# A change to a kernel

A Trainium2 kernel in Tile for eight cores. Each change is traced through the code before it is run; then its result is given, and at the end why.

## The inputs

From the reference program:

~~~python
kernel_name = 'mk_adaln_d1_jaxref_r4_916952'
~~~

The reference program's inputs, by name, type and shape, before any split over the cores:

~~~text
L0_attn_x: bfloat16 [2, 2048, 256]
L0_attn_ln1_w: bfloat16 [256]
L0_attn_ln1_b: bfloat16 [256]
L0_attn_q_w: bfloat16 [64, 256]
L0_attn_q_b: bfloat16 [64]
L0_attn_k_w: bfloat16 [64, 256]
L0_attn_k_b: bfloat16 [64]
L0_attn_v_w: bfloat16 [256, 256]
L0_attn_v_b: bfloat16 [256]
L0_attn_o_w: bfloat16 [256, 256]
L0_attn_o_b: bfloat16 [256]
L0_attn_ln2_w: bfloat16 [256]
L0_attn_ln2_b: bfloat16 [256]
L0_attn_f1_w: bfloat16 [1024, 256]
L0_attn_f1_b: bfloat16 [1024]
L0_attn_f2_w: bfloat16 [256, 1024]
L0_attn_f2_b: bfloat16 [256]
L0_ffn_gate_w: bfloat16 [8, 256]
L0_ffn_w1: bfloat16 [8, 1024, 256]
L0_ffn_b1: bfloat16 [8, 1024]
L0_ffn_w2: bfloat16 [8, 256, 1024]
L0_ffn_b2: bfloat16 [8, 256]
L0_c: bfloat16 [2, 256]
L0_wmod: bfloat16 [256, 1536]
~~~

## The kernel

This version passes the check below. Parts that the changes do not touch are left out, as marked.

~~~python
# ... lines 1 to 3 stand in the diff
F32 = mybir.dt.float32
I32 = mybir.dt.int32
U32 = mybir.dt.uint32
ALU = mybir.AluOpType
ACT = mybir.ActivationFunctionType
ENG = mybir.EngineType
ALL = ("core_a", "core_b", "hbm")
SHARE = {
    "w1n": ("raw", 4), "f1n": ("raw", 4), "ys": ("raw", 4), "f2n": ("raw", 4), "w2n": ("raw", 4),
# ... lines 13 to 26 left out
def kernel(tc, ins, outs):
    nc = tc.nc
    V, S, G, T = nc.vector, nc.scalar, nc.gpsimd, nc.tensor
    out = outs[0]
    def a(n):
# ... lines 32 to 48 stand in the diff
        V.memset(ones[:], 1.0)
        for y in yls:
            V.memset(y[:], 0.0)
        idb = tl([128, 128], BF, "idb")
        G.affine_select(out=idb[:], in_=ones[:], pattern=[[-1, 128]], compare_op=ALU.is_equal, fill=0.0, base=0, channel_multiplier=1)
        crow = tl([2, 128], BF, "crow")
        x = tl([128, 4, 256], BF, "x")
        xv = a("x")[0].rearrange("(i p) d -> p i d", p=128)
# ... lines 57 to 61 left out
        w1n = tl([128, 8, 256], BF, "w1n")
        f1n = tl([128, 8, 256], BF, "f1n")
        f2n = tl([128, 2, 1024], BF, "f2n")
        w2n = tl([128, 2, 1024], BF, "w2n")
        rows = tl([1, 2, 256], BF, "rows")
        gwn = tl([8, 256], BF, "gwn")
# ... lines 68 to 97 stand in the diff
        va = tl([128, 4, 260], BF, "va")
        G.memset(va[:, :, 256:260], 1.0)
        onesf = tl([128, 128], F32, "onesf")
        G.memset(onesf[:], 1.0)
        idf = tl([128, 128], F32, "idf")
        G.affine_select(out=idf[:], in_=onesf[:], pattern=[[-1, 128]], compare_op=ALU.is_equal, fill=0.0, base=0, channel_multiplier=1)
        mask = tl([128, 3, 128], BF, "mask")
# ... lines 105 to 122 left out
        G.affine_select(out=ust[:], in_=ones[:], pattern=[[1, 128]], compare_op=ALU.is_gt, fill=0.0, base=0, channel_multiplier=-1)
# ... lines 124 to 137 left out
        ) as cc:
            def stats(src, tiles, name):
                n = len(tiles)
                st = tl([128, n, 6], F32, name + "st")
                mv = tl([128, n, 2], F32, name + "mv")
                for j, i in enumerate(tiles):
                    V.bn_stats(st[:, j, :], src[:, i, :])
                for j in range(n):
                    V.bn_aggr(mv[:, j, :], st[:, j, :])
                return mv
            def rstd_sqrt(mv, name):
                n = mv.shape[1]
                sd = tl([128, n], F32, name + "sd")
                S.activation(sd[:], mv[:, :, 1], ACT.Sqrt, bias=eps[:])
                r = tl([128, n], F32, name + "r")
                V.reciprocal(out=r[:], in_=sd[:])
                return r, sd
            def rstd_newton(E, mv, name):
# ... lines 156 to 166 stand in the diff
                    E.scalar_tensor_tensor(out=c[:], in0=s[:], scalar=-0.5, in1=v[:], op0=ALU.mult, op1=ALU.mult)
                    y2 = tl([128, n], F32, f"{name}y{it + 1}")
# ... lines 169 to 253 stand in the diff
            wqk = tl([128, 2, 128], BF, "wqk")
            S.copy(wqk[:], wqp[:])
            wop = pt([128, 2, 256], BF, "wop")
            for k in range(2):
                for o in range(2):
# ... lines 259 to 287 stand in the diff
                    for k in range(2):
# ... lines 289 to 329 stand in the diff
            cc.wait_inc(cc.sems[2], 16, acquire=[w1all[1][:]])
            cc.wait_inc(cc.sems[3], 16, acquire=[w2all[:]])
            mcp = pt([128, 8], F32, "mcp")
            for j, c0 in enumerate((512, 640, 1280, 1408, 768, 896, 1024, 1152)):
# ... lines 334 to 336 left out
            lo = tl([128, 4], F32, "lo")
            V.tensor_scalar(out=lo[:], in0=mcp[:, 0:4], scalar1=-0.25, scalar2=None, op0=ALU.min)
            hi = tl([128, 4], F32, "hi")
            V.tensor_scalar(out=hi[:], in0=mcp[:, 0:4], scalar1=0.25, scalar2=None, op0=ALU.max)
# ... lines 341 to 353 stand in the diff
            gap = pt([128, 256], F32, "gap")
            for k in range(2):
# ... lines 356 to 401 stand in the diff
            pf = tl([128, 257], BF, "pf")
# ... lines 403 to 413 stand in the diff
                q = qkT[R, 0, j * 128 : j * 128 + 128]
                np_ = pt([128, 257], F32, "nump")
                T.matmul(np_[:], sT[hf][:, j * 128 : j * 128 + 128], va[:, hf * 2, 0:257], start=True, stop=False)
                if j:
                    T.matmul(np_[:], sT[hf][:, 256:384], va[:, i, 0:257], start=False, stop=False)
# ... lines 419 to 436 stand in the diff
                G.tensor_tensor(out=pre[:, i, :], in0=pre[:, i, :], in1=xb[:, i, :], op=ALU.add)
            x2 = tl([128, 4, 256], F32, "x2")
            n3 = tl([128, 4, 256], BF, "n3")
            xf = tl([128, 2, 2, 2, 128], F32, "xf")
            lg = tl([128, 4, 8], F32, "lg")
            mx = tl([128, 4, 8], F32, "mx")
# ... lines 443 to 485 stand in the diff
                    in0=iota8[:].unsqueeze(1).unsqueeze(1).to_broadcast([128, 2, 2, 8]),
# ... lines 487 to 493 stand in the diff
            T.matmul(rflat[:, 0:4, :], ust[:], mflat, start=True, stop=False, skip_group_check=True)
            for i in range(4):
                T.matmul(rflat[:, i + 1 : 5, :], ones[:], mflat[:, i : i + 1, :].to_broadcast([128, 4 - i, 16]), start=False, stop=False, skip_group_check=True)
                T.matmul(rkp[:, :, 1, :], ones[:], m12[:, i, 0:1, :].to_broadcast([128, 5, 8]), start=False, stop=(i == 3), skip_group_check=True)
            vals = tl([128, 4, 8], I32, "vals")
            V.tensor_scalar(out=vals[:, 0, :], in0=rkp[:, 4, 1, :], scalar1=1.0, scalar2=None, op0=ALU.max)
            rk2 = tl([128, 4, 2, 8], F32, "rk2")
# ... lines 501 to 506 stand in the diff
            tot = tl([128, 2, 8], F32, "tot")
            V.tensor_copy(tot[:], rkp[:, 4, :, :])
# ... lines 509 to 512 left out
            WHY = "sums of 0/1 masks over this core's 512 tokens, each token choosing two different experts"
            shp = {}
            regv = {}
            for eng, nm, et in ((T, "t", ENG.PE), (V, "v", ENG.DVE), (S, "s", ENG.Activation)):
                _, cv = nc.values_load_multi_w_load_instructions(vals[0:1, 0, :], engines=[et], min_val=1, max_val=512, skip_runtime_bounds_check_because=WHY)
# ... lines 518 to 521 left out
            cmp_ = tl([128, 2, 2, 1024], BF, "cmp")
            cT = [tl([128, 4, 512], BF, f"cT{c}") for c in range(2)]
            posr = tl([128, 2, 512], F16, "posr")
            dl = tl([128, 4], F32, "dl")
# ... lines 526 to 530 left out
            def onehot(e):
                pes[e] = pe = tl([128, 4, 512], BF, "pe")
                for i in range(4):
                    V.tensor_scalar(out=sr(pe[:, i, :], "v", e), in0=sr(iota1[:], "v", e), scalar1=rk[:, i, e : e + 1], scalar2=None, op0=ALU.is_equal)
            def gather(e):
                xes[e] = xe = tl([128, 2, 512], BF, "xe", bufs=2)
                for d in range(2):
                    px = pt([128, 512], F32, "px")
                    for i in range(4):
                        T.matmul(sr(px[:], "t", e), n3[:, i, d * 128 : d * 128 + 128], sr(pes[e][:, i, :], "t", e), start=(i == 0), stop=(i == 3))
                    if d == 0:
                        V.tensor_scalar(out=sr(xe[:, d, :], "v", e), in0=sr(px[:], "v", e), scalar1=cb1[:, d : d + 1], scalar2=sb_[:, d : d + 1], op0=ALU.mult, op1=ALU.add)
                    else:
                        S.activation(sr(xe[:, d, :], "s", e), sr(px[:], "s", e), ACT.Identity, bias=sb_[:, d : d + 1], scale=cb1[:, d : d + 1])
            def hidden(e, t):
# ... lines 546 to 551 left out
                b = vc[:, e * 8 + t : e * 8 + t + 1]
                if t % 2 == 0:
                    V.tensor_scalar(out=sr(hs[:, t, :], "v", e), in0=sr(ph[:], "v", e), scalar1=b, scalar2=0.0, op0=ALU.add, op1=ALU.max)
                else:
                    S.activation(sr(hs[:, t, :], "s", e), sr(ph[:], "s", e), ACT.Relu, bias=b)
# ... lines 557 to 563 stand in the diff
                if j % 4 == 3:
                    S.activation(sr(yls[e % 2][:, d, 0:512], "s", e), sr(py[:], "s", e), ACT.Identity, bias=gb2[:, e, d : d + 1], scale=gb[:, d : d + 1])
            def compact(e):
                yl = yls[e % 2]
                V.tensor_copy(cmp_[:, 0, :, bass.ds(base[8 + e], 512)], yl[:, :, 0:512])
                V.tensor_copy(cmp_[:, 1, :, bass.ds(base[16 + e], 512)], yl[:, :, bass.ds(base[e], 512)])
            def combiner(j):
                V.tensor_scalar(out=cT[j % 2][:, j // 2, :], in0=posr[:, j % 2, :], scalar1=slotid[:, j // 2 : j // 2 + 1], scalar2=None, op0=ALU.is_equal)
            def positions():
# ... lines 573 to 578 left out
                V.tensor_tensor(out=pm[:], in0=rkp[:, 0:4, :, :], in1=off[:].unsqueeze(1).to_broadcast([128, 4, 2, 8]), op=ALU.add)
                V.tensor_tensor(out=dl[:], in0=mx[:, :, 1], in1=mx[:, :, 0], op=ALU.subtract)
                V.tensor_tensor(out=pm[:], in0=pm[:], in1=m12[:], op=ALU.mult)
# ... lines 582 to 628 stand in the diff
                    for s in range(4):
                        T.matmul(ab[c][:], cT[c][:, s, i * 128 : i * 128 + 128], ys[:, c, s, :], start=(s == 0), stop=(s == 3))
                o1 = tl([128, 256], F32, "o1", bufs=2)
                V.scalar_tensor_tensor(out=o1[:], in0=ab[0][:], scalar=g12[:, 0, i : i + 1], in1=x2[:, i, :], op0=ALU.mult, op1=ALU.add)
# ... lines 633 to 639 left out
~~~

## The check

Each version is built for the chip and then run in the instruction-level simulator with its race detector on. The run must end, and the outputs must be finite and agree with the reference within bounds. A version can fail by a data race, a semaphore race, a deadlock, NaN or inf, wrong values, a read of memory that it has not written, or a refusal by the build. The simulator fills memory that was never written with NaN and refuses most reads of bytes that still belong to an earlier tile. Tile gives a tile its slot at its first write; tiles of one tag take their slots in the order in which the code first writes them, while other ready work may be reordered; a deadlock over slots is found when the kernel is built.

## Change 1, to the kernel above

~~~diff
--- before.py
+++ after.py
@@ -1,3 +1,4 @@
+from contextlib import ExitStack
 from concourse import bass, mybir
 BF = mybir.dt.bfloat16
 F16 = mybir.dt.float16
@@ -32,17 +33,20 @@
         return ins["L0_attn_" + n]
     def f(n):
         return ins["L0_ffn_" + n]
-    with tc.sbuf_pool(name="sb", bufs=1) as sb, tc.psum_pool(name="ps", bufs=1) as pp:
+    with tc.sbuf_pool(name="sb", bufs=1) as sb, tc.psum_pool(name="ps", bufs=1) as pp, ExitStack() as es:
         def tl(shape, dt, name, bufs=1):
             tag, bufs = SHARE.get(name, (name, bufs))
             return sb.tile(shape, dt, name=name, tag=tag, bufs=bufs)
-        def pt(shape, dt, name, tag="ps", bufs=6):
+        def pt(shape, dt, name, tag="ps", bufs=5):
             return pp.tile(shape, dt, name=name, tag=tag, bufs=bufs)
         eps = tl([128, 1], F32, "eps")
         V.memset(eps[:], 1e-5)
+        one = tl([128, 1], F32, "one")
+        V.memset(one[:], 1.0)
         warm = tl([128, 1], F32, "warm")
         S.activation(warm[:], eps[:], ACT.Tanh)
         yls = [tl([128, 2, 1024], BF, f"yl{j}") for j in range(2)]
+        va8 = tl([8, 128], BF, "va8")
         vr = tl([128, 128], BF, "vr")
         V.memset(vr[:], 0.0)
         ones = tl([128, 128], BF, "ones")
@@ -68,30 +72,30 @@
         L = nc.sync.dma_start
         L(out=x[:, 0:2, :], in_=xv[:, 0:2, :])
         L(out=crow[:], in_=ins["L0_c"][:, :].rearrange("o (k p) -> (o k) p", p=128))
+        L(out=x[:, 2:4, :], in_=xv[:, 2:4, :])
         L(out=wmod[:, :, 0:512], in_=wm[:, :, 0:512])
-        L(out=x[:, 2:4, :], in_=xv[:, 2:4, :])
         L(out=w1n[:], in_=f("w1")[0].rearrange("(h p) d -> p h d", p=128))
         L(out=qkn[0:64, :], in_=a("q_w")[:, :])
         L(out=qkn[64:128, :], in_=a("k_w")[:, :])
         L(out=won[:], in_=a("o_w").rearrange("(k p) d -> p k d", p=128))
         L(out=wvn[:], in_=a("v_w").rearrange("(k p) d -> p k d", p=128))
         L(out=wmod[:, :, 512:1536], in_=wm[:, :, 512:1536])
+        L(out=w2n[:], in_=f("w2")[0].rearrange("(k p) h -> p k h", p=128))
         L(out=f1n[:], in_=a("f1_w").rearrange("(h p) d -> p h d", p=128))
         L(out=f2n[:], in_=a("f2_w").rearrange("(k p) h -> p k h", p=128))
-        L(out=w2n[:], in_=f("w2")[0].rearrange("(k p) h -> p k h", p=128))
-        def vec(lo, n, src):
-            G.dma_start(out=vr[lo : lo + n, :], in_=src.rearrange("(k p) -> k p", p=128))
-        vec(80, 2, a("ln1_w"))
-        vec(82, 2, a("ln1_b"))
+        def vec(dst, lo, n, src):
+            G.dma_start(out=dst[lo : lo + n, :], in_=src.rearrange("(k p) -> k p", p=128))
+        vec(va8, 0, 2, a("ln1_w"))
+        vec(va8, 2, 2, a("ln1_b"))
+        vec(va8, 4, 2, a("v_b"))
         for j, n in enumerate(("q_b", "k_b")):
             src = a(n).rearrange("(o u p) -> o u p", o=1, u=1).to_broadcast([1, 2, 64])
-            G.dma_start(out=vr[86 + j : 87 + j, :].rearrange("o (u p) -> o u p", u=2), in_=src)
-        vec(84, 2, a("v_b"))
+            G.dma_start(out=va8[6 + j : 7 + j, :].rearrange("o (u p) -> o u p", u=2), in_=src)
         G.dma_start(out=rows[:, 0, :], in_=a("o_b").rearrange("(o p) -> o p", o=1))
         G.dma_start(out=rows[:, 1, :], in_=a("f2_b").rearrange("(o p) -> o p", o=1))
-        vec(88, 2, a("ln2_w"))
-        vec(90, 2, a("ln2_b"))
-        vec(92, 8, a("f1_b"))
+        vec(vr, 88, 2, a("ln2_w"))
+        vec(vr, 90, 2, a("ln2_b"))
+        vec(vr, 92, 8, a("f1_b"))
         G.dma_start(out=vr[0:64, :], in_=f("b1").rearrange("e (h p) -> (e h) p", p=128))
         G.dma_start(out=vr[64:80, :], in_=f("b2").rearrange("e (h p) -> (e h) p", p=128))
         G.dma_start(out=gwn[:], in_=f("gate_w")[:, :])
@@ -156,11 +160,9 @@
                 n = mv.shape[1]
                 v = tl([128, n], F32, name + "v")
                 E.tensor_scalar(out=v[:], in0=mv[:, :, 1], scalar1=1e-5, scalar2=None, op0=ALU.add)
-                h = tl([128, n], I32, name + "h")
-                V.tensor_scalar(out=h[:], in0=v[:].bitcast(I32), scalar1=1, scalar2=None, op0=ALU.logical_shift_right)
                 y = tl([128, n], F32, name + "y0")
-                E.tensor_scalar(out=y[:].bitcast(I32), in0=h[:], scalar1=-1, scalar2=0x5F3759DF, op0=ALU.mult, op1=ALU.add)
-                for it in range(3):
+                E.tensor_scalar(out=y[:].bitcast(I32), in0=v[:].bitcast(I32), scalar1=-0.5, scalar2=float(0x5F3759DF), op0=ALU.mult, op1=ALU.add)
+                for it in range(2):
                     s = tl([128, n], F32, f"{name}s{it}")
                     E.tensor_tensor(out=s[:], in0=y[:], in1=y[:], op=ALU.mult)
                     c = tl([128, n], F32, f"{name}c{it}")
@@ -169,85 +171,74 @@
                     E.scalar_tensor_tensor(out=y2[:], in0=c[:], scalar=1.5, in1=y[:], op0=ALU.add, op1=ALU.mult)
                     y = y2
                 return y
-            def normalise(src, dst, tiles, mv, r, name):
-                j = len(tiles) - 1
-                nm = tl([128, 1], F32, name + "nm")
-                V.scalar_tensor_tensor(out=nm[:], in0=mv[:, j, 0:1], scalar=-1.0, in1=r[:, j : j + 1], op0=ALU.mult, op1=ALU.mult)
-                S.activation(dst[:, tiles[j], :], src[:, tiles[j], :], ACT.Identity, bias=nm[:], scale=r[:, j : j + 1])
-                for j, i in enumerate(tiles[:-1]):
-                    V.tensor_scalar(out=dst[:, i, :], in0=src[:, i, :], scalar1=mv[:, j, 0:1], scalar2=r[:, j : j + 1], op0=ALU.subtract, op1=ALU.mult)
-            HALF = ((0, 1), (2, 3))
             def send(dst, src, s):
                 cc.remote_dma_broadcast_einops(dst[:], src, remote_sem=cc.sems[s], repeat="R p f -> S p R f")
             def warm_pe(n, dep):
                 p = pt([128, 128], F32, "wp")
                 for _ in range(n):
                     T.matmul(p[0 : dep.shape[1], :], dep, ones[:], start=True, stop=True)
-            def trans1q(src, dst, k, q):
+            def evac(E, dst, src):
+                (E.copy if E is S else E.tensor_copy)(dst, src)
+            def trans1q(E, src, dst, k, q):
                 p = pt([128, 512], BF, "tp")
                 for t in range(4):
                     T.transpose(p[:, t * 128 : t * 128 + 128], src[:, q * 4 + t, k * 128 : k * 128 + 128], idb[:])
-                S.copy(dst[:, q * 512 : q * 512 + 512], p[:])
-            def trans2q(src, dst, q):
+                evac(E, dst[:, q * 512 : q * 512 + 512], p[:])
+            def trans2q(E, src, dst, q):
                 p = pt([128, 2, 256], BF, "tp")
                 for t in range(2):
                     for k in range(2):
                         c = (q * 2 + t) * 128
                         T.transpose(p[:, t, k * 128 : k * 128 + 128], src[:, k, c : c + 128], idb[:])
-                S.copy(dst[:, q * 512 : q * 512 + 512], p[:].rearrange("p t d -> p (t d)"))
+                evac(E, dst[:, q * 512 : q * 512 + 512], p[:].rearrange("p t d -> p (t d)"))
+            def norm1(E, src, dst, i, mv, j, r, nm=None):
+                if E is S:
+                    S.activation(dst[:, i, :], src[:, i, :], ACT.Identity, bias=nm[:], scale=r[:, j : j + 1])
+                else:
+                    V.tensor_scalar(out=dst[:, i, :], in0=src[:, i, :], scalar1=mv[:, j, 0:1], scalar2=r[:, j : j + 1], op0=ALU.subtract, op1=ALU.mult)
+            def negmean(mv, j, r, name):
+                nm = tl([128, 1], F32, name)
+                V.scalar_tensor_tensor(out=nm[:], in0=mv[:, j, 0:1], scalar=-1.0, in1=r[:, j : j + 1], op0=ALU.mult, op1=ALU.mult)
+                return nm
+            def bc(t, n=2):
+                return t.unsqueeze(1).to_broadcast([128, n, 256])
+            A, B = (0, 1), (2, 3)
+            hA, hB = slice(0, 2), slice(2, 4)
+            es.enter_context(tc.manual_schedule(engines={ENG.PE, ENG.DVE, ENG.Activation}))
             cp = pt([128, 2], BF, "cp")
             T.transpose(cp[:], crow[:], idb[0:2, 0:2])
             th = tl([128, 2], F32, "th")
             S.activation(th[:], cp[:], ACT.Tanh, scale=0.5)
+            S.activation(warm[:], th[:, 0:1], ACT.Sqrt, scale=0.0)
+            mv0A = stats(x, A, "l0A")
             ch = tl([128, 2], F32, "ch")
             V.tensor_scalar(out=ch[:], in0=cp[:], scalar1=0.5, scalar2=None, op0=ALU.mult)
             scc = tl([128, 2], BF, "scc")
             V.scalar_tensor_tensor(out=scc[:], in0=th[:], scalar=1.0, in1=ch[:], op0=ALU.add, op1=ALU.mult)
-            S.activation(warm[:], th[:, 0:1], ACT.Sqrt, scale=0.0)
             mp = pt([128, 512], F32, "mp")
             for k in range(2):
                 T.matmul(mp[:], scc[:, k : k + 1].to_broadcast([128, 128]), wmod[:, k, 0:512], start=(k == 0), stop=(k == 1))
+            mv0B = stats(x, B, "l0B")
+            r0A, _ = rstd_sqrt(mv0A, "l0A")
             n0 = tl([128, 4, 256], BF, "n0")
-            mvs = [stats(x, t, f"l0{hf}") for hf, t in enumerate(HALF)]
-            rs = [rstd_sqrt(mvs[hf], f"l0{hf}") for hf in range(2)]
-            for hf, t in enumerate(HALF):
-                normalise(x, n0, t, mvs[hf], rs[hf][0], f"l0{hf}")
+            norm1(V, x, n0, 0, mv0A, 0, r0A)
+            norm1(V, x, n0, 1, mv0A, 1, r0A)
+            r0B, _ = rstd_sqrt(mv0B, "l0B")
+            norm1(V, x, n0, 2, mv0B, 0, r0B)
+            norm1(V, x, n0, 3, mv0B, 1, r0B)
             sa = tl([128, 256], BF, "sa")
             ca1 = tl([128, 256], BF, "ca1")
-            V.tensor_scalar(out=ca1[:], in0=mp[:, 256:512], scalar1=1.0, scalar2=None, op0=ALU.add)
+            S.activation(ca1[:], mp[:, 256:512], ACT.Identity, bias=one[:])
             S.copy(sa[:], mp[:, 0:256])
             h = tl([128, 4, 256], BF, "h")
-            def bc(t, n=2):
-                return t.unsqueeze(1).to_broadcast([128, n, 256])
-            for hf in range(2):
-                R = slice(hf * 2, hf * 2 + 2)
-                V.tensor_tensor(out=n0[:, R, :], in0=n0[:, R, :], in1=bc(ca1[:]), op=ALU.mult)
-                V.tensor_tensor(out=h[:, R, :], in0=n0[:, R, :], in1=bc(sa[:]), op=ALU.add)
-            obp = pt([128, 2, 256], F32, "obp")
-            T.matmul(obp[:], ones[0:1, :], rows[:], start=True, stop=True)
-            ob = tl([128, 2, 256], F32, "ob")
-            S.copy(ob[:], obp[:])
-            ho = tl([128, 4, 256], F32, "ho")
-            for i in range(4):
-                G.tensor_tensor(out=ho[:, i, :], in0=h[:, i, :], in1=ob[:, 0, :], op=ALU.add)
+            V.tensor_tensor(out=n0[:, hA, :], in0=n0[:, hA, :], in1=bc(ca1[:]), op=ALU.mult)
+            V.tensor_tensor(out=n0[:, hB, :], in0=n0[:, hB, :], in1=bc(ca1[:]), op=ALU.mult)
+            V.tensor_tensor(out=h[:, hA, :], in0=n0[:, hA, :], in1=bc(sa[:]), op=ALU.add)
+            V.tensor_tensor(out=h[:, hB, :], in0=n0[:, hB, :], in1=bc(sa[:]), op=ALU.add)
             w1T = tl([128, 2, 1024], BF, "w1T")
             for q in range(2):
-                trans1q(w1n, w1T[:, 0, :], 0, q)
+                trans1q(S, w1n, w1T[:, 0, :], 0, q)
             send(w1all[0], w1T[:, 0, :], 1)
-            hn = tl([128, 4, 256], BF, "hn")
-            mvs = [stats(h, t, f"l1{hf}") for hf, t in enumerate(HALF)]
-            rs = [rstd_sqrt(mvs[hf], f"l1{hf}") for hf in range(2)]
-            S.activation(warm[:], rs[1][1][:, 0:1], ACT.Exp, scale=0.0)
-            for hf, t in enumerate(HALF):
-                normalise(h, hn, t, mvs[hf], rs[hf][0], f"l1{hf}")
-            vcp = pt([128, 128], BF, "vcp")
-            T.transpose(vcp[:], vr[:], idb[:])
-            vc = tl([128, 128], F32, "vc")
-            V.tensor_copy(vc[:], vcp[:])
-            vcb = tl([128, 2], BF, "vcb")
-            V.tensor_copy(vcb[:], vcp[:, 84:86])
-            qb1 = tl([128, 2], F32, "qb1")
-            V.tensor_scalar(out=qb1[:], in0=vc[:, 86:88], scalar1=1.0, scalar2=None, op0=ALU.add)
             wqp = pt([128, 2, 128], BF, "wqp")
             for k in range(2):
                 T.transpose(wqp[:, k, :], qkn[:, k * 128 : k * 128 + 128], idb[:])
@@ -259,29 +250,51 @@
                     T.transpose(wop[:, k, o * 128 : o * 128 + 128], won[:, o, k * 128 : k * 128 + 128], idb[:])
             woT = tl([128, 2, 256], BF, "woT")
             S.copy(woT[:], wop[:])
+            mv1A = stats(h, A, "l1A")
+            vcp = pt([128, 8], BF, "vcp")
+            T.transpose(vcp[:], va8[:], idb[0:8, 0:8])
             wvp = pt([128, 2, 256], F32, "wvp")
             for k in range(2):
                 for m in range(2):
                     T.matmul(wvp[:, k, :], wvn[:, m, k * 128 : k * 128 + 128], woT[:, m, :], start=(m == 0), stop=(m == 1))
+            r1A, _ = rstd_sqrt(mv1A, "l1A")
             wov = tl([128, 2, 256], BF, "wov")
             S.copy(wov[:], wvp[:])
+            hn = tl([128, 4, 256], BF, "hn")
+            norm1(V, h, hn, 0, mv1A, 0, r1A)
+            norm1(V, h, hn, 1, mv1A, 1, r1A)
+            mv1B = stats(h, B, "l1B")
+            r1B, sd1B = rstd_sqrt(mv1B, "l1B")
+            v8 = tl([128, 8], F32, "v8")
+            V.tensor_copy(v8[:], vcp[:])
+            vcb = tl([128, 2], BF, "vcb")
+            V.tensor_copy(vcb[:], vcp[:, 4:6])
+            qb1 = tl([128, 2], F32, "qb1")
+            V.tensor_scalar(out=qb1[:], in0=v8[:, 6:8], scalar1=1.0, scalar2=None, op0=ALU.add)
+            nm1B = negmean(mv1B, 1, r1B, "l1Bnm")
+            norm1(V, h, hn, 2, mv1B, 0, r1B)
+            norm1(S, h, hn, 3, mv1B, 1, r1B, nm1B)
             vbp = pt([1, 256], F32, "vbp")
             for m in range(2):
                 T.matmul(vbp[:], vcb[:, m : m + 1], woT[:, m, :], start=(m == 0), stop=(m == 1))
             vbo = tl([1, 256], BF, "vbo")
-            S.copy(vbo[:], vbp[:])
-            def transposed(src, dst, tiles, w0, b0):
+            def transposed(src, dst, tiles, w, b, E1):
                 n = len(tiles) * 128
                 c0 = tiles[0] * 128
                 p = pt([128, 2, n], BF, "xtp")
                 for k in range(2):
                     for j, i in enumerate(tiles):
                         T.transpose(p[:, k, j * 128 : j * 128 + 128], src[:, i, k * 128 : k * 128 + 128], idb[:])
-                V.tensor_scalar(out=dst[:, 0, c0 : c0 + n], in0=p[:, 0, :], scalar1=vc[:, w0 : w0 + 1], scalar2=vc[:, b0 : b0 + 1], op0=ALU.mult, op1=ALU.add)
-                S.activation(dst[:, 1, c0 : c0 + n], p[:, 1, :], ACT.Identity, bias=vc[:, b0 + 1 : b0 + 2], scale=vc[:, w0 + 1 : w0 + 2])
+                for k in range(2):
+                    if k and E1 is S:
+                        S.activation(dst[:, k, c0 : c0 + n], p[:, k, :], ACT.Identity, bias=b[:, k : k + 1], scale=w[:, k : k + 1])
+                    else:
+                        V.tensor_scalar(out=dst[:, k, c0 : c0 + n], in0=p[:, k, :], scalar1=w[:, k : k + 1], scalar2=b[:, k : k + 1], op0=ALU.mult, op1=ALU.add)
             xnT = tl([128, 2, 512], BF, "xnT")
-            for t in HALF:
-                transposed(hn, xnT, t, 80, 82)
+            transposed(hn, xnT, A, v8[:, 0:2], v8[:, 2:4], S)
+            S.copy(vbo[:], vbp[:])
+            transposed(hn, xnT, B, v8[:, 0:2], v8[:, 2:4], S)
+            S.activation(warm[:], xnT[:, 1, 511:512], ACT.Exp, scale=0.0)
             qkp = pt([128, 2, 256], F32, "qkp")
             for pr in (1, 0):
                 for hf in range(2):
@@ -289,41 +302,65 @@
                         T.matmul(qkp[hf * 64 : hf * 64 + 64, pr, :], wqk[:, k, pr * 64 : pr * 64 + 64], xnT[:, k, hf * 256 : hf * 256 + 256], start=(k == 0), stop=(k == 1))
             eqk = tl([128, 2, 256], F32, "eqk")
             qkT = tl([128, 2, 256], BF, "qkT")
-            for pr in (1, 0):
-                S.activation(eqk[:, pr, :], qkp[:, pr, :], ACT.Exp, bias=vc[:, 86 + pr : 87 + pr])
+            def phi(pr):
                 V.tensor_scalar(out=eqk[:, pr, :], in0=eqk[:, pr, :], scalar1=1.0, scalar2=None, op0=ALU.min)
                 V.scalar_tensor_tensor(out=qkT[:, pr, :], in0=qkp[:, pr, :], scalar=qb1[:, pr : pr + 1], in1=eqk[:, pr, :], op0=ALU.add, op1=ALU.max)
-            for i in range(4):
+            S.activation(eqk[:, 1, :], qkp[:, 1, :], ACT.Exp, bias=v8[:, 7:8])
+            phi(1)
+            def value(i, E):
                 vp = pt([128, 256], F32, "vp")
                 T.matmul(vp[:], ones[0:1, :], vbo[:], start=True, stop=False)
                 for k in range(2):
                     T.matmul(vp[:], xnT[:, k, i * 128 : i * 128 + 128], wov[:, k, :], start=False, stop=(k == 1))
-                (S.copy if i % 2 else V.tensor_copy)(va[:, i, 0:256], vp[:])
+                evac(E, va[:, i, 0:256], vp[:])
+            value(0, S)
+            value(1, V)
             k2 = tl([128, 4, 2, 64], BF, "k2")
-            for hf in range(2):
-                kp = pt([128, 2, 64], BF, "kp")
-                for j in range(2):
-                    T.transpose(kp[:, j, :], qkT[hf * 64 : hf * 64 + 64, 1, j * 128 : j * 128 + 128], idb[hf * 64 : hf * 64 + 64, hf * 64 : hf * 64 + 64])
-                V.tensor_copy(k2[:, hf * 2 : hf * 2 + 2, 0, :], kp[:])
-                S.copy(k2[:, hf * 2 : hf * 2 + 2, 1, :], kp[:])
+            kp = pt([128, 4, 64], BF, "kp")
+            for i in range(4):
+                R = slice(i // 2 * 64, i // 2 * 64 + 64)
+                T.transpose(kp[:, i, :], qkT[R, 1, i % 2 * 128 : i % 2 * 128 + 128], idb[R, R])
+            V.tensor_copy(k2[:, :, 0, :], kp[:])
+            value(2, S)
+            value(3, V)
             kvp = pt([64, 257], F32, "kvp")
             for i in range(4):
                 T.matmul(kvp[:], k2[:, i, 0, :], va[:, i, 0:257], start=(i == 0), stop=(i == 3))
+            S.activation(eqk[:, 0, :], qkp[:, 0, :], ACT.Exp, bias=v8[:, 6:7])
             kv = tl([64, 260], BF, "kv")
             V.memset(kv[:, 256:260], 0.0)
             V.tensor_copy(kv[:, 0:257], kvp[:])
             send(kvall, kv[:], 0)
+            phi(0)
+            S.copy(k2[:, :, 1, :], kp[:])
+            S.activation(warm[:], eqk[:, 0, 0:1], ACT.Sqrt, scale=0.0)
+            obp = pt([128, 2, 256], F32, "obp")
+            T.matmul(obp[:], ones[0:1, :], rows[:], start=True, stop=True)
+            ob = tl([128, 2, 256], F32, "ob")
+            S.copy(ob[:], obp[:])
+            ho = tl([128, 4, 256], F32, "ho")
+            for i in range(4):
+                G.tensor_tensor(out=ho[:, i, :], in0=h[:, i, :], in1=ob[:, 0, :], op=ALU.add)
             h0p = pt([128, 257], F32, "h0p")
             for i in range(2):
                 T.matmul(h0p[:], k2[:, i, :, :].rearrange("p a b -> p (a b)"), va[:, i, 0:257], start=(i == 0), stop=(i == 1))
             h0 = tl([128, 257], BF, "h0")
             S.copy(h0[:], h0p[:])
-            for q in range(2):
-                trans1q(w1n, w1T[:, 1, :], 1, q)
+            trans1q(S, w1n, w1T[:, 1, :], 1, 0)
+            trans1q(V, w1n, w1T[:, 1, :], 1, 1)
             send(w1all[1], w1T[:, 1, :], 2)
+            sT = []
+            for hf in range(2):
+                R = slice(hf * 64, hf * 64 + 64)
+                sp = pt([128, 384], F32, "sp")
+                T.matmul(sp[:, 0:256], qkT[R, 1, 0:128], qkT[R, 0, 0:256], start=True, stop=True)
+                T.matmul(sp[:, 256:384], qkT[R, 1, 128:256], qkT[R, 0, 128:256], start=True, stop=True)
+                s_ = tl([128, 384], BF, f"sT{hf}")
+                V.tensor_tensor(out=s_[:], in0=sp[:], in1=mask[:].rearrange("p a b -> p (a b)"), op=ALU.mult)
+                sT.append(s_)
             w2T = tl([128, 2048], BF, "w2T")
             for q in range(4):
-                trans2q(w2n, w2T, q)
+                trans2q(S if q % 2 else V, w2n, w2T, q)
             send(w2all, w2T[:], 3)
             cc.wait_inc(cc.sems[0], 16, acquire=[kvall[:]])
             cc.wait_inc(cc.sems[1], 16, acquire=[w1all[0][:]])
@@ -341,13 +378,11 @@
             sg = tl([128, 4], F32, "sg")
             V.tensor_scalar(out=sg[:], in0=mcp[:, 0:4], scalar1=0.0, scalar2=None, op0=ALU.is_ge)
             V.tensor_copy(mc[:, 4:6], mcp[:, 4:6])
+            V.tensor_tensor(out=hi[:], in0=hi[:], in1=lo[:], op=ALU.subtract)
             V.tensor_scalar(out=mc[:, 6:8], in0=mcp[:, 6:8], scalar1=1.0, scalar2=None, op0=ALU.add)
-            V.tensor_tensor(out=hi[:], in0=hi[:], in1=lo[:], op=ALU.subtract)
             V.tensor_tensor(out=hi[:], in0=hi[:], in1=sg[:], op=ALU.mult)
             V.tensor_tensor(out=mc[:, 0:4], in0=hi[:], in1=lo[:], op=ALU.add)
             gb, sb_, cb1 = mc[:, 2:4], mc[:, 4:6], mc[:, 6:8]
-            gb2 = tl([128, 8, 2], F32, "gb2")
-            V.tensor_tensor(out=gb2[:], in0=vc[:, 64:80].rearrange("p (e k) -> p e k", k=2), in1=gb.unsqueeze(1).to_broadcast([128, 8, 2]), op=ALU.mult)
             gad = tl([128, 2, 128], BF, "gad")
             for k in range(2):
                 V.tensor_scalar(out=gad[:, k, :], in0=idb[:], scalar1=mc[:, k : k + 1], scalar2=None, op0=ALU.mult)
@@ -356,46 +391,11 @@
                 T.matmul(gap[:, k * 128 : k * 128 + 128], mc[:, k : k + 1].to_broadcast([128, 128]), idf[:], start=True, stop=True)
             gar = tl([128, 256], F32, "gar")
             S.copy(gar[:], gap[:])
-            fw = tl([128, 2, 2048], BF, "fw")
-            f1T = fw[:, 0, :].rearrange("p (k h) -> p k h", k=2)
-            f2T = fw[:, 1, :].rearrange("p (t d) -> p t d", t=8)
-            for k in range(2):
-                for q in range(2):
-                    trans1q(f1n, f1T[:, k, :], k, q)
-            for q in range(4):
-                p = pt([128, 2, 256], F32, "tp")
-                for t in range(2):
-                    for k in range(2):
-                        c = (q * 2 + t) * 128
-                        T.matmul(p[:, t, k * 128 : k * 128 + 128], f2n[:, k, c : c + 128], gad[:, k, :], start=True, stop=True)
-                (S.copy if q % 2 else V.tensor_copy)(f2T[:, q * 2 : q * 2 + 2, :], p[:])
-            gtp = pt([128, 2, 8], BF, "gtp")
-            for k in range(2):
-                T.transpose(gtp[:, k, :], gwn[:, k * 128 : k * 128 + 128], idb[0:8, 0:8])
-            gT = tl([128, 2, 8], F32, "gT")
-            V.tensor_copy(gT[:], gtp[:])
-            gS = tl([128, 2, 8], F32, "gS")
-            for k in range(2):
-                V.tensor_scalar(out=gS[:, k, :], in0=gT[:, k, :], scalar1=cb1[:, k : k + 1], scalar2=None, op0=ALU.mult)
-            gsp = pt([128, 2, 8], F32, "gsp")
-            for k in range(2):
-                T.matmul(gsp[:, 0, :], onesf[:], gS[:, k, :], start=(k == 0), stop=(k == 1))
-            for k in range(2):
-                T.matmul(gsp[:, 1, :], sb_[:, k : k + 1].to_broadcast([128, 128]), gT[:, k, :], start=(k == 0), stop=(k == 1))
-            gsc = tl([128, 2, 8], F32, "gsc")
-            V.tensor_copy(gsc[:], gsp[:])
-            gC = tl([128, 2, 8], F32, "gC")
-            for k in range(2):
-                V.scalar_tensor_tensor(out=gC[:, k, :], in0=gsc[:, 0, :], scalar=-1.0 / 256, in1=gS[:, k, :], op0=ALU.mult, op1=ALU.add)
-            sT = []
-            for hf in range(2):
-                R = slice(hf * 64, hf * 64 + 64)
-                sp = pt([128, 384], F32, "sp")
-                T.matmul(sp[:, 0:256], qkT[R, 1, 0:128], qkT[R, 0, 0:256], start=True, stop=True)
-                T.matmul(sp[:, 256:384], qkT[R, 1, 128:256], qkT[R, 0, 128:256], start=True, stop=True)
-                s_ = tl([128, 384], BF, f"sT{hf}")
-                V.tensor_tensor(out=s_[:], in0=sp[:], in1=mask[:].rearrange("p a b -> p (a b)"), op=ALU.mult)
-                sT.append(s_)
+            xb = tl([128, 4, 256], F32, "xb")
+            xbr = tl([128, 256], F32, "xbr")
+            G.tensor_tensor(out=xbr[:], in0=gar[:], in1=ob[:, 1, :], op=ALU.mult)
+            for i in range(4):
+                G.tensor_tensor(out=xb[:, i, :], in0=x[:, i, :], in1=xbr[:], op=ALU.add)
             pfp = pt([128, 257], F32, "pfp")
             for n, r in enumerate(PRED):
                 T.matmul(pfp[:], wid[:, r, :], kvall[:, r, 0:257], start=(n == 0), stop=(n == 5))
@@ -403,11 +403,7 @@
             V.tensor_copy(pf[:], pfp[:])
             x1 = tl([128, 4, 256], F32, "x1")
             den = tl([128, 4], F32, "den")
-            xb = tl([128, 4, 256], F32, "xb")
-            xbr = tl([128, 256], F32, "xbr")
-            G.tensor_tensor(out=xbr[:], in0=gar[:], in1=ob[:, 1, :], op=ALU.mult)
-            for i in range(4):
-                G.tensor_tensor(out=xb[:, i, :], in0=x[:, i, :], in1=xbr[:], op=ALU.add)
+            nps = []
             for i in range(4):
                 hf, j = i // 2, i % 2
                 R = slice(hf * 64, hf * 64 + 64)
@@ -419,18 +415,45 @@
                 if hf:
                     T.matmul(np_[:], q, h0[R, :], start=False, stop=False)
                 T.matmul(np_[:], q, pf[R, :], start=False, stop=True)
-                V.tensor_scalar(out=den[:, i : i + 1], in0=np_[:, 256:257], scalar1=1e-6, scalar2=None, op0=ALU.add)
+                nps.append(np_)
+            def den1(i):
+                V.tensor_scalar(out=den[:, i : i + 1], in0=nps[i][:, 256:257], scalar1=1e-6, scalar2=None, op0=ALU.add)
+            def rec1(i):
                 V.reciprocal(out=den[:, i : i + 1], in_=den[:, i : i + 1])
-                V.scalar_tensor_tensor(out=x1[:, i, :], in0=np_[:, 0:256], scalar=den[:, i : i + 1], in1=ho[:, i, :], op0=ALU.mult, op1=ALU.add)
+            def x11(i):
+                V.scalar_tensor_tensor(out=x1[:, i, :], in0=nps[i][:, 0:256], scalar=den[:, i : i + 1], in1=ho[:, i, :], op0=ALU.mult, op1=ALU.add)
             hn2 = tl([128, 4, 256], BF, "hn2")
             x2T = tl([128, 2, 512], BF, "x2T")
-            S.activation(warm[:], den[:, 0:1], ACT.Sqrt, scale=0.0)
-            mvs = [stats(x1, t, f"l2{hf}") for hf, t in enumerate(HALF)]
-            rs = [rstd_sqrt(mvs[hf], f"l2{hf}") for hf in range(2)]
-            S.activation(warm[:], rs[1][1][:, 0:1], ACT.Gelu, scale=0.0)
-            for hf, t in enumerate(HALF):
-                normalise(x1, hn2, t, mvs[hf], rs[hf][0], f"l2{hf}")
-                transposed(hn2, x2T, t, 88, 90)
+            den1(0), den1(1), rec1(0), rec1(1), x11(0), x11(1)
+            mv2A = stats(x1, A, "l2A")
+            den1(2), den1(3), rec1(2), rec1(3)
+            r2A, sd2A = rstd_sqrt(mv2A, "l2A")
+            S.activation(warm[:], sd2A[:, 0:1], ACT.Gelu, scale=0.0)
+            norm1(V, x1, hn2, 0, mv2A, 0, r2A)
+            norm1(V, x1, hn2, 1, mv2A, 1, r2A)
+            x11(2)
+            fw = tl([128, 2, 2048], BF, "fw")
+            f1T = fw[:, 0, :].rearrange("p (k h) -> p k h", k=2)
+            f2T = fw[:, 1, :].rearrange("p (t d) -> p t d", t=8)
+            for k in range(2):
+                for q in range(2):
+                    trans1q(S, f1n, f1T[:, k, :], k, q)
+            vrp = pt([128, 128], BF, "vrp")
+            T.transpose(vrp[:], vr[:], idb[:])
+            vc = tl([128, 128], F32, "vc")
+            S.copy(vc[:], vrp[:])
+            transposed(hn2, x2T, A, vc[:, 88:90], vc[:, 90:92], V)
+            x11(3)
+            mv2B = stats(x1, B, "l2B")
+            def gate2(q):
+                p = pt([128, 2, 256], F32, "tp")
+                for t in range(2):
+                    for k in range(2):
+                        c = (q * 2 + t) * 128
+                        T.matmul(p[:, t, k * 128 : k * 128 + 128], f2n[:, k, c : c + 128], gad[:, k, :], start=True, stop=True)
+                return p
+            def gate2e(E, q, p):
+                evac(E, f2T[:, q * 2 : q * 2 + 2, :], p[:])
             pre = tl([128, 4, 256], F32, "pre")
             for i in range(4):
                 G.tensor_tensor(out=pre[:, i, :], in0=x1[:, i, :], in1=gar[:], op=ALU.mult)
@@ -443,43 +466,45 @@
             mi = tl([128, 4, 8], U32, "mi")
             mif = tl([128, 4, 2], F32, "mif")
             m12 = tl([128, 4, 2, 8], BF, "m12")
-            for hf, tiles in enumerate(HALF):
-                yp = [pt([128, 256], F32, "yp") for i in range(2)]
-                gl = None
-                for t in range(8):
-                    gp = pt([128, 256], F32, "gp", tag="gp", bufs=2)
-                    for k in range(2):
-                        T.matmul(gp[:], f1T[:, k, t * 128 : t * 128 + 128], x2T[:, k, hf * 256 : hf * 256 + 256], start=(k == 0), stop=(k == 1))
-                    gl = tl([128, 256], BF, "gl", bufs=4)
-                    S.activation(gl[:], gp[:], ACT.Gelu, bias=vc[:, 92 + t : 93 + t])
-                    for j in range(2):
-                        T.matmul(yp[j][:], gl[:, j * 128 : j * 128 + 128], f2T[:, t, :], start=(t == 0), stop=(t == 7))
-                if hf == 1:
-                    S.activation(warm[:], gl[:, 0:1], ACT.Sqrt, scale=0.0)
+            yp, gls = {}, {}
+            def f1mm(hf, t):
+                gp = pt([128, 256], F32, "gp", tag="gp", bufs=3)
+                for k in range(2):
+                    T.matmul(gp[:], f1T[:, k, t * 128 : t * 128 + 128], x2T[:, k, hf * 256 : hf * 256 + 256], start=(k == 0), stop=(k == 1))
+                gls[t] = gl = tl([128, 256], BF, "gl", bufs=4)
+                S.activation(gl[:], gp[:], ACT.Gelu, bias=vc[:, 92 + t : 93 + t])
+            def f2mm(hf, t):
+                for j in range(2):
+                    if t == 0:
+                        yp[hf, j] = pt([128, 256], F32, "yp")
+                    T.matmul(yp[hf, j][:], gls[t][:, j * 128 : j * 128 + 128], f2T[:, t, :], start=(t == 0), stop=(t == 7))
+            def addx2(hf):
+                for j in range(2):
+                    V.tensor_tensor(out=x2[:, hf * 2 + j, :], in0=yp[hf, j][:], in1=pre[:, hf * 2 + j, :], op=ALU.add)
+            def xftrans(hf):
+                p = pt([128, 2, 2, 128], F32, "xfp")
+                for j in range(2):
+                    for k in range(2):
+                        T.transpose(p[:, j, k, :], x2[:, hf * 2 + j, k * 128 : k * 128 + 128], idf[:])
+                return p
+            def xfcopy(hf, p):
+                for j in range(2):
+                    evac(S if j and hf else V, xf[:, hf, j, :, :], p[:, j, :, :])
+            def logits(hf):
+                p = pt([128, 2, 8], F32, "lgp")
+                for j in range(2):
+                    for k in range(2):
+                        T.matmul(p[:, j, :], xf[:, hf, j, k, :], gC[:, k, :], start=(k == 0), stop=(k == 1))
+                return p
+            def top2(hf, p, r3):
+                tiles = (A, B)[hf]
                 for j, i in enumerate(tiles):
-                    V.tensor_tensor(out=x2[:, i, :], in0=yp[j][:], in1=pre[:, i, :], op=ALU.add)
-                xfp = pt([128, 2, 2, 128], F32, "xfp")
-                for j, i in enumerate(tiles):
-                    for k in range(2):
-                        T.transpose(xfp[:, j, k, :], x2[:, i, k * 128 : k * 128 + 128], idf[:])
-                for j in range(2):
-                    S.copy(xf[:, hf, j, :, :], xfp[:, j, :, :])
-                lgp = pt([128, 2, 8], F32, "lgp")
-                for j in range(2):
-                    for k in range(2):
-                        T.matmul(lgp[:, j, :], xf[:, hf, j, k, :], gC[:, k, :], start=(k == 0), stop=(k == 1))
-                mv = stats(x2, tiles, f"l3{hf}")
-                if hf:
-                    r3, _ = rstd_sqrt(mv, f"l3{hf}")
-                else:
-                    r3 = rstd_newton(V, mv, f"l3{hf}")
-                for j, i in enumerate(tiles):
-                    V.scalar_tensor_tensor(out=lg[:, i, :], in0=lgp[:, j, :], scalar=r3[:, j : j + 1], in1=gsc[:, 1, :], op0=ALU.mult, op1=ALU.add)
+                    V.scalar_tensor_tensor(out=lg[:, i, :], in0=p[:, j, :], scalar=r3[:, j : j + 1], in1=gsc[:, 1, :], op0=ALU.mult, op1=ALU.add)
                 for i in tiles:
                     V.max(mx[:, i, :], lg[:, i, :])
                 for i in tiles:
                     V.max_index(mi[:, i, :], mx[:, i, :], lg[:, i, :])
-                R = slice(hf * 2, hf * 2 + 2)
+                R = (hA, hB)[hf]
                 V.tensor_copy(mif[:, R, :], mi[:, R, 0:2])
                 V.tensor_tensor(
                     out=m12[:, R, :, :],
@@ -487,7 +512,72 @@
                     in1=mif[:, R, :].unsqueeze(3).to_broadcast([128, 2, 2, 8]),
                     op=ALU.is_equal,
                 )
-                normalise(x2, n3, tiles, mv, r3, f"l3{hf}")
+            f1mm(0, 0)
+            g2 = [gate2(0), gate2(1)]
+            gate2e(V, 0, g2[0])
+            f1mm(0, 1)
+            gate2e(V, 1, g2[1])
+            g2 += [gate2(2), gate2(3)]
+            gate2e(V, 2, g2[2])
+            gate2e(V, 3, g2[3])
+            r2B = rstd_newton(V, mv2B, "l2B")
+            norm1(V, x1, hn2, 2, mv2B, 0, r2B)
+            norm1(V, x1, hn2, 3, mv2B, 1, r2B)
+            for t in range(2, 10):
+                if t < 8:
+                    f1mm(0, t)
+                f2mm(0, t - 2)
+                if t == 5:
+                    gtp = pt([128, 2, 8], BF, "gtp")
+                    for k in range(2):
+                        T.transpose(gtp[:, k, :], gwn[:, k * 128 : k * 128 + 128], idb[0:8, 0:8])
+                    gT = tl([128, 2, 8], F32, "gT")
+                    V.tensor_copy(gT[:], gtp[:])
+                    gS = tl([128, 2, 8], F32, "gS")
+                    for k in range(2):
+                        V.tensor_scalar(out=gS[:, k, :], in0=gT[:, k, :], scalar1=cb1[:, k : k + 1], scalar2=None, op0=ALU.mult)
+                if t == 7:
+                    transposed(hn2, x2T, B, vc[:, 88:90], vc[:, 90:92], V)
+                    gsp = pt([128, 2, 8], F32, "gsp")
+                    for k in range(2):
+                        T.matmul(gsp[:, 0, :], onesf[:], gS[:, k, :], start=(k == 0), stop=(k == 1))
+                    for k in range(2):
+                        T.matmul(gsp[:, 1, :], sb_[:, k : k + 1].to_broadcast([128, 128]), gT[:, k, :], start=(k == 0), stop=(k == 1))
+                    gsc = tl([128, 2, 8], F32, "gsc")
+                    V.tensor_copy(gsc[:], gsp[:])
+                    gC = tl([128, 2, 8], F32, "gC")
+                    for k in range(2):
+                        V.scalar_tensor_tensor(out=gC[:, k, :], in0=gsc[:, 0, :], scalar=-1.0 / 256, in1=gS[:, k, :], op0=ALU.mult, op1=ALU.add)
+                    gb2 = tl([128, 8, 2], F32, "gb2")
+                    V.tensor_tensor(out=gb2[:], in0=vc[:, 64:80].rearrange("p (e k) -> p e k", k=2), in1=gb.unsqueeze(1).to_broadcast([128, 8, 2]), op=ALU.mult)
+            addx2(0)
+            mv3A = stats(x2, A, "l3A")
+            r3A = rstd_newton(V, mv3A, "l3A")
+            for t in range(10):
+                if t < 8:
+                    f1mm(1, t)
+                if t >= 2:
+                    f2mm(1, t - 2)
+                if t == 4:
+                    xfp = xftrans(0)
+                    xfcopy(0, xfp)
+                if t == 7:
+                    lgpA = logits(0)
+                    top2(0, lgpA, r3A)
+            norm1(V, x2, n3, 0, mv3A, 0, r3A)
+            norm1(V, x2, n3, 1, mv3A, 1, r3A)
+            S.activation(warm[:], gls[7][:, 0:1], ACT.Sqrt, scale=0.0)
+            addx2(1)
+            mv3B = stats(x2, B, "l3B")
+            xfp = xftrans(1)
+            warm_pe(8, ones[:])
+            xfcopy(1, xfp)
+            r3B, _ = rstd_sqrt(mv3B, "l3B")
+            lgpB = logits(1)
+            warm_pe(10, ones[:])
+            top2(1, lgpB, r3B)
+            nm3B = negmean(mv3B, 1, r3B, "l3Bnm")
+            norm1(S, x2, n3, 3, mv3B, 1, r3B, nm3B)
             rkp = pt([128, 5, 2, 8], F32, "rkp")
             mflat = m12[:].rearrange("p i c e -> p i (c e)")
             rflat = rkp[:].rearrange("p i c e -> p i (c e)")
@@ -501,6 +591,8 @@
             V.scalar_tensor_tensor(out=rk2[:], in0=rkp[:, 0:4, :, :], scalar=1.0, in1=m12[:], op0=ALU.add, op1=ALU.mult)
             rk = tl([128, 4, 8], F32, "rk")
             V.tensor_tensor(out=rk[:], in0=rk2[:, :, 0, :], in1=rk2[:, :, 1, :], op=ALU.add)
+            norm1(V, x2, n3, 2, mv3B, 0, r3B)
+            warm_pe(6, ones[:])
             V.tensor_copy(vals[:, 1, :], rkp[:, 4, 0, :])
             zero8 = tl([128, 8], F32, "zero8")
             V.memset(zero8[:], 0.0)
@@ -557,7 +649,7 @@
             def output(e, j):
                 d = j // 4
                 if j % 4 == 0:
-                    pys[e, d] = pt([128, 512], F32, "py", tag="gp", bufs=2)
+                    pys[e, d] = pt([128, 512], F32, "py", tag="gp", bufs=3)
                 py = pys[e, d]
                 for t in (j % 4 * 2, j % 4 * 2 + 1):
                     T.matmul(sr(py[:], "t", e), w2all[:, e, t * 256 + d * 128 : t * 256 + d * 128 + 128], sr(hss[e][:, t, :], "t", e), start=(t == 0), stop=(t == 7))
@@ -582,47 +674,47 @@
                 pos32 = tl([128, 4, 2], F32, "pos32")
                 V.tensor_reduce(out=pos32[:], in_=pm[:], axis=mybir.AxisListType.X, op=ALU.add)
                 V.tensor_copy(pos[:], pos32[:])
-            with tc.manual_schedule(engines={ENG.PE, ENG.DVE, ENG.Activation}):
-                onehot(0)
-                onehot(1)
-                gather(0)
-                positions()
-                _, base = nc.values_load_multi_w_load_instructions(vals[0:1, 1:4, :].rearrange("p a e -> p (a e)"), engines=[ENG.DVE], min_val=0, max_val=512, skip_runtime_bounds_check_because=WHY)
-                for e in range(-1, 8):
-                    for t in range(8):
-                        if e + 1 < 8:
-                            hidden(e + 1, t)
-                        if e >= 0:
-                            output(e, t)
-                        if t == 3:
-                            if e + 2 < 8:
-                                gather(e + 2)
-                            if e >= 1:
-                                compact(e - 1)
-                    if e + 3 < 8:
-                        onehot(e + 3)
-                    if e == 0:
-                        S.activation(dl[:], dl[:], ACT.Tanh, scale=0.5)
-                        V.tensor_scalar(out=g12[:, 0, :], in0=dl[:], scalar1=-0.5, scalar2=0.5, op0=ALU.mult, op1=ALU.add)
-                        V.tensor_scalar(out=g12[:, 1, :], in0=dl[:], scalar1=0.5, scalar2=0.5, op0=ALU.mult, op1=ALU.add)
-                        for c in range(2):
-                            pp_ = pt([128, 512], F32, "posp")
-                            for i in range(4):
-                                T.matmul(pp_[:, i * 128 : i * 128 + 128], pos[:, i, c : c + 1].to_broadcast([128, 128]), idb[:], start=True, stop=True)
-                            S.copy(posr[:, c, :], pp_[:])
-                    if 1 <= e < 7:
-                        combiner(e - 1)
-                    if e == 6:
-                        combiner(6)
-                        combiner(7)
-                compact(7)
-                ys = tl([128, 2, 4, 256], BF, "ys")
-                for c in range(2):
-                    for s in range(4):
-                        tp = pt([128, 256], BF, "tp")
-                        for d in range(2):
-                            T.transpose(tp[:, d * 128 : d * 128 + 128], cmp_[:, c, d, s * 128 : s * 128 + 128], idb[:])
-                        (S.copy if s % 2 else V.tensor_copy)(ys[:, c, s, :], tp[:])
+            onehot(0)
+            onehot(1)
+            gather(0)
+            positions()
+            _, base = nc.values_load_multi_w_load_instructions(vals[0:1, 1:4, :].rearrange("p a e -> p (a e)"), engines=[ENG.DVE], min_val=0, max_val=512, skip_runtime_bounds_check_because=WHY)
+            for e in range(-1, 8):
+                for t in range(8):
+                    if e + 1 < 8:
+                        hidden(e + 1, t)
+                    if e >= 0:
+                        output(e, t)
+                    if t == 3:
+                        if e + 2 < 8:
+                            gather(e + 2)
+                        if e >= 1:
+                            compact(e - 1)
+                if e + 3 < 8:
+                    onehot(e + 3)
+                if e == 5:
+                    S.activation(dl[:], dl[:], ACT.Tanh, scale=0.5)
+                    V.tensor_scalar(out=g12[:, 0, :], in0=dl[:], scalar1=-0.5, scalar2=0.5, op0=ALU.mult, op1=ALU.add)
+                    V.tensor_scalar(out=g12[:, 1, :], in0=dl[:], scalar1=0.5, scalar2=0.5, op0=ALU.mult, op1=ALU.add)
+                if e == 0:
+                    for c in range(2):
+                        pp_ = pt([128, 512], F32, "posp")
+                        for i in range(4):
+                            T.matmul(pp_[:, i * 128 : i * 128 + 128], pos[:, i, c : c + 1].to_broadcast([128, 128]), idb[:], start=True, stop=True)
+                        S.copy(posr[:, c, :], pp_[:])
+                if 1 <= e < 7:
+                    combiner(e - 1)
+                if e == 6:
+                    combiner(6)
+                    combiner(7)
+            compact(7)
+            ys = tl([128, 2, 4, 256], BF, "ys")
+            for c in range(2):
+                for s in range(4):
+                    tp = pt([128, 256], BF, "tp")
+                    for d in range(2):
+                        T.transpose(tp[:, d * 128 : d * 128 + 128], cmp_[:, c, d, s * 128 : s * 128 + 128], idb[:])
+                    (S.copy if s % 2 else V.tensor_copy)(ys[:, c, s, :], tp[:])
             for i in range(4):
                 ab = [pt([128, 256], F32, "ab") for c in range(2)]
                 for c in range(2):
~~~

### Trace

1. Hunks in diff order.
- Import of `ExitStack`; `es` joins the outer `with`; default `ps` bufs 6 to 5; new tiles `one` and `va8`.
- Load order: `x[:, 2:4]` earlier, `w2n` before `f1n`. Eight small rows move from `vr` 80..87 to `va8` 0..7.
- `rstd_newton`: shift removed, seed by one multiply-add, 2 trips instead of 3.
- `manual_schedule` for PE, DVE and Activation now opens before `cp`; layer norm, `w1T` and weight preparation are reordered.
- `vcp` shrinks to `[128, 8]`. The two `kp` tiles `[128, 2, 64]` become one `[128, 4, 64]`. `sT`, `obp` and `ho` move.
- `gb2`, gate weights, `fw` and `gsc` move into the f1/f2 loop. Four `np_` tiles are kept in `nps`; `gp` gets 3 slots.
- f1/f2 loop is pipelined by two; `warm_pe` calls added; `norm1(V, x2, n3, 2, ...)` comes after `rk`.
- `py` bufs 3; the inner manual block is dissolved; gate tanh moves to `e == 5`.

2. PSUM space. Tag `ps` has 5 slots and `gp` 3, one bank each: 8 banks, the Trainium skill's PSUM total. The largest printed tiles, such as `[128, 2, 256]` F32, take 2048 bytes, one bank. The sum fits among the printed tags.

3. Slots under a fixed engine order: can a first write find five `ps` tiles whose readers come later?
- At `wvp`: `vcp` is still unread, so 2 live.
- At the first `xtp`: `vbp` and it, 2.
- At `kvp`: `qkp` (until `phi(0)`), `kp` (until the copy to `k2[:, :, 1, :]`) and `kvp`, 3, plus at most value tiles whose copies already precede.
- At the fourth `np_`: 4 live; `pfp` was copied to `pf`.
- At the f1n `tp` tiles: `np_` 3 awaits `x11(3)`, so 2.
- At `gate2(1)`: 2. In the loop at t=5: `yp` twice and `gtp`, 3; at t=7, `yp` twice and `xtp`, then `gsp`, 3.
- In the second loop at t=4: `yp` twice and `xfp`, 3.
- At `px` of `gather(0)`: `rkp` and `px`.
None reaches a sixth. For `gl` with 4 slots, trip t writes t while t-2 and t-1 await use: 3 live. No slot cycle appears.

4. `va8`: who writes its eight rows? `vec(va8, 0, 2, ...)`, `vec(va8, 2, 2, ...)` and `vec(va8, 4, 2, ...)` fill 0..5, and `va8[6 + j : 7 + j, :]` fills 6 and 7. The transpose `T.transpose(vcp[:], va8[:], idb[0:8, 0:8])` reads exactly these. Readers agree: `v8[:, 0:2]`, `v8[:, 2:4]`, `vcp[:, 4:6]`, bias `v8[:, 7:8]` for pr=1 and `v8[:, 6:7]` for pr=0. In `vr`, rows 80..87 stay zero from the memset, and the remaining readers take 64:80, 88:92 and `92 + t`. All are written.

5. Newton seed: `in1`-free form, v's bits times -0.5 plus 1597463007. The Trainium skill says VectorE computes in fp32, with integers exact only below 2^24, so the seed's low bits are lost, a step of about 128 in the bit pattern. That is tiny beside the seed's own 3.4 percent error. Two trips leave about 0.17 percent and then 5e-6. Values stay within a plausible bound.

6. Raw tag: w1n, w2n, f1n, f2n take the four slots and `ys` comes later. `w1n` has its last reader in `trans1q(V, w1n, w1T[:, 1, :], 1, 1)`, long before `ys`. This likely closes for that tag. Other `SHARE` entries are left out.

7. The merged `kp`. Before:
`for hf in range(2): kp = pt([128, 2, 64], BF, "kp")`, with one tile, hence one bank, per half.
Now one `kp = pt([128, 4, 64], BF, "kp")`, 512 bytes, a single bank, and
`R = slice(i // 2 * 64, i // 2 * 64 + 64)`,
`T.transpose(kp[:, i, :], qkT[R, 1, ...], idb[R, R])`.
Trips: i=0 reads partitions 0..63, writes kp columns 0..63. i=1 reads 0..63, columns 64..127. i=2 reads 64..127, columns 128..191. i=3 reads 64..127, columns 192..255. The output covers all 128 partitions each time.

8. Is anything ordering i=1 before i=2? The operand's start partition sets the row tile: trips 0 and 1 use array rows 0..63, trips 2 and 3 rows 64..127. The Trainium skill's PSUM page says that different row tiles may not access the same PSUM bank at the same time, that the ISA does not prevent it, and that TensorE writes from different row tiles of one tiling mode into one bank × quadrant raise the collision error. Columns being disjoint does not help, since the rule goes by bank and quadrant. All four quadrants are written by both.

9. Could program order on PE close it? Matmuls start and complete in order, but the tensor-engine page has tiles on different row groups overlapping, starts about 4 ns apart. Tile puts only queue order between two TensorE instructions on one tile. Between i=1 and i=2 no other instruction or wait is written: all four read `qkT[:, 1, :]`, already produced by `phi(1)`, and `idb`. The first reader, `V.tensor_copy(k2[:, :, 0, :], kp[:])`, comes after all four. Nothing separates them.

10. Are there other mixed row tiles nearby? Each `sp` is its own tile per `hf`. The K=1 `ones[0:1, :]` matmul into `vp` uses rows that the following 128-row matmul also uses, so those conflict on a row group and do not overlap. `np_` for one i uses a single `R`, around full-row matmuls. `qkp` halves contract over 128 rows and differ in column tile, which the skill allows. Only `kp` gained two disjoint row tiles.

11. Remaining places. `es` closes `manual_schedule` after `cc` exits; the printed lines do not show what that does. `g12` is written at `e == 5` and read only in the final loop. `n3` tile 2 is written before `gather(0)`. `warm_pe` writes an own `wp` tile with `dep` 128 wide; nothing reads it.

12. Weighing: values, slots and written bytes hold. The certain item is `kp`: two row tiles write one PSUM bank back to back with no wait, on every schedule, since PE order is fixed. The forecast is a PSUM bank conflict reported as a race at the third transpose into `kp`.

Verdict before the run: it fails with a data race (chance of passing: 17 in 100).

### Result

The version failed with a data race.

~~~text
concourse.bass_interp.WorkerRaceCondition: Worker process crashed during simulation: 1 (exit code 1), 2 (exit code 1), 3 (exit code 1), 4 (exit code 1), 5 (exit code 1), 6 (exit code 1), 7 (exit code 1), 8 (exit code 1)
Worker 1 raised bass_rust.PsumBankConflict: PSUM bank conflict (core 0): PE WRITE(kp_368) and the earlier PE WRITE(kp_368) both use PSUM bank 3, partitions 0-31, and nothing orders them: the earlier instruction is PE instruction #96 and engine PE is only synchronized with PE instructions through #80. PSUM collision: two Tensor Engine matmuls from different row tiles (stationary operands at SBUF partitions 0 and 64, tiling mode 64x128) write the same PSUM bank quadrant (partitions 0-127 and 0-127) without ordering. The PE array runs different row tiles of one tiling mode concurrently; on trn2 t [cut]
Prior Instruction I-370 :  PE Matmult out=[dt.bfloat16@kp_368_set+64:[[256, 128], [1, 64]]] in=[dt.bfloat16@idb_115_set:[[128, 64], [1, 64]], dt.bfloat16@qkT_353_set+384:[[512, 64], [1, 128]]] start_tensor_calc=True stop_tensor_calc=True is_transpose=True tile_size=(64, 128) tile_position=(0, 0) ldweights=False  layer=timed_kernel
Current Instruction I-371 :  PE Matmult out=[dt.bfloat16@kp_368_set+128:[[256, 128], [1, 64]]] in=[dt.bfloat16@idb_115_set+8256:[[128, 64], [1, 64]], dt.bfloat16@qkT_353_set+33024:[[512, 64], [1, 128]]] start_tensor_calc=True stop_tensor_calc=True is_transpose=True tile_size=(64, 128) tile_position=(64, 0) ldweights=False  layer=timed_kernel
Prior Instruction Traceback:
File "kernel.py", line 322, in kernel
T.transpose(kp[:, i, :], qkT[R, 1, i % 2 * 128 : i % 2 * 128 + 128], idb[R, R])
~~~

## Trying a fix

Steps 7 to 9 found this fault. The cut message's I-370 is `i=1`, tile_position (0, 0), and I-371 is `i=2`, tile_position (64, 0); both write kp_368, PSUM bank 3. A repair has to give each row tile its own live PSUM tile.

~~~diff
--- before.py
+++ after.py
@@ -317,9 +317,10 @@
             value(1, V)
             k2 = tl([128, 4, 2, 64], BF, "k2")
-            kp = pt([128, 4, 64], BF, "kp")
+            kps = [pt([128, 2, 64], BF, "kp") for hf in range(2)]
             for i in range(4):
                 R = slice(i // 2 * 64, i // 2 * 64 + 64)
-                T.transpose(kp[:, i, :], qkT[R, 1, i % 2 * 128 : i % 2 * 128 + 128], idb[R, R])
-            V.tensor_copy(k2[:, :, 0, :], kp[:])
+                T.transpose(kps[i // 2][:, i % 2, :], qkT[R, 1, i % 2 * 128 : i % 2 * 128 + 128], idb[R, R])
+            for hf in range(2):
+                V.tensor_copy(k2[:, hf * 2 : hf * 2 + 2, 0, :], kps[hf][:])
             value(2, S)
             value(3, V)
@@ -333,5 +334,6 @@
             send(kvall, kv[:], 0)
             phi(0)
-            S.copy(k2[:, :, 1, :], kp[:])
+            for hf in range(2):
+                S.copy(k2[:, hf * 2 : hf * 2 + 2, 1, :], kps[hf][:])
             S.activation(warm[:], eqk[:, 0, 0:1], ACT.Sqrt, scale=0.0)
             obp = pt([128, 2, 256], F32, "obp")
~~~

Both halves stay live until the ScalarE copies, so their banks differ and each bank sees one row tile. The cost is one more `ps` slot: at `value(3, V)` there are `qkp`, two `kp` and two `vp`, five of five. `kvp` then needs a freed `vp`, whose copies precede it and wait for nothing later, so no slot cycle should arise. The main risk is a fault later in this large change that the early stop hid. Chance of passing: 82 in 100.

The patched version passed the check.

The run bears out that two live `kp` tiles remove the conflict, and that three `ps` slots held by the two halves and `qkp` cause no deadlock; the patched version was not run on a chip. It cures the fault without a wait between the two row tiles' transposes. Separate tiles are not the only repair, as the text before the patch has it: a wait between the second and the third transpose would also order them. It gives up the single tile with its single VectorE and ScalarE copies, and takes one more `ps` slot. No run tested the other hunks alone.

## Why change 1 failed

The rule that decides the case stands in the Trainium skill's PSUM page: TensorE writes from different row tiles of one tiling mode may not meet in one bank and quadrant, and queue order on PE does not keep them apart.

The kernel before change 1 was protected by allocating a separate `kp` inside `for hf in range(2)`. The hazard is real on the chip too: the skill page reports the collision error for such writes, or silently wrong sums for very narrow ones.

The trace in hindsight. The forecast was right, and for the real cause. Steps 7 to 9 decided it and hold.

These two statements are false. Step 1 lists `fw` among what moves into the f1/f2 loop; `fw` is allocated and both its halves are filled before `for t in range(2, 10)`, and nothing in the forecast rests on it. Step 4 says of `vr` that "the remaining readers take 64:80, 88:92 and `92 + t`"; `hidden` also reads `vc[:, e * 8 + t : e * 8 + t + 1]`, columns 0..63. The load of `b1` into `vr[0:64, :]` writes them, so nothing follows.

Step 3's slot count passes over `hidden`, whose `ph` allocation is left out, and step 6 rests on a partly left-out `SHARE`. The patched version shares those lines, so its pass settles these doubts for the check.

To carry over. When a change merges PSUM tiles filled by TensorE, compare the start partitions of the contracted operands: different row tiles of one tiling mode, such as those at 0 and 64 here, that write one bank and quadrant need separate tiles, or a wait or an explicit drain between them, even on disjoint columns.
